# A change to a kernel

A Trainium2 kernel in raw Bass. Each change is traced through the code before it is run; then its result is given, and at the end why.

## The inputs

From the reference program:

~~~python
kernel_name = 'mk_decoder_postln_d1_seqx_r4_9b294b'
~~~

The reference program's inputs, by name, type and shape:

~~~text
x: float32 [4, 512, 256]
ctx_1024: float32 [4, 512, 256]
mask_Bx1x1xS2_ff0: float32 [4, 1, 1, 512]
L0_attn_Wq: float32 [256, 256]
L0_attn_bq: float32 [256]
L0_attn_Wk: float32 [256, 256]
L0_attn_bk: float32 [256]
L0_attn_Wv: float32 [256, 256]
L0_attn_bv: float32 [256]
L0_attn_Wg: float32 [256, 1]
L0_attn_bg: float32 [1]
L0_xattn_Wq: float32 [256, 256]
L0_xattn_bq: float32 [256]
L0_xattn_Wk: float32 [256, 256]
L0_xattn_bk: float32 [256]
L0_xattn_Wv: float32 [256, 256]
L0_xattn_bv: float32 [256]
L0_xattn_Wo: float32 [256, 256]
L0_xattn_bo: float32 [256]
L0_ffn_clip_x: float32 [1]
L0_ffn_clip_down: float32 [1]
L0_ffn_w_gate: float32 [704, 256]
L0_ffn_w_up: float32 [704, 256]
L0_ffn_w_down: float32 [256, 704]
~~~

## The kernel

This version passes the check below. Parts that the changes do not touch are left out, as marked.

~~~python
import math
from contextlib import ExitStack
import numpy as np
import concourse.bass as bass
from concourse import mybir
F32 = mybir.dt.float32
BF16 = mybir.dt.bfloat16
F16 = mybir.dt.float16
I32 = mybir.dt.int32
ALU = mybir.AluOpType
ACT = mybir.ActivationFunctionType
AX = mybir.AxisListType
P = 128
B, S, H = 4, 512, 256
NH, DH = 16, 16
I = 704
HC = H // P
CH = NH // HC
NT = S // P
GH = 4
NG = NH // GH
TG = GH * NT
VC = 32
IT = -(-I // P)
ISZ = [min(P, I - P * i) for i in range(IT)]
PARTS = 3
SPLIT_Q = (0, 1, 2, 0, 1, 0)
SPLIT_K = (0, 0, 0, 1, 1, 2)
SK = len(SPLIT_Q) * DH
# ... lines 30 to 41 stand in the diff
FT = B * S // P
TC = B * S // 512
STACK_DMAS = 2 * PARTS
class Step:
    def __init__(self, p1, shift, p2, norm, fetch, stacks):
        self.p1, self.shift, self.p2, self.norm, self.fetch, self.stacks = p1, shift, p2, norm, fetch, stacks
        self.items = [[] for _ in range(TG)]
def expand(task):
    what, rest = task[0], task[1:]
    if what in ("q", "k"):
        jobs = [(what, *rest, c) for c in range(HC)]
        return [j for job in jobs for j in (job, ("middle", *job), ("low", *job))]
    if what == "v":
        return [(what, *rest, i) for i in range(NT // 2)]
    if what == "gate":
# ... lines 57 to 64 stand in the diff
        return [("x1", *rest, t) for t in range(NT)] + [("x1T", *rest, c) for c in range(HC)]
    if what == "wo":
        return [("c2T", *rest, c) for c in range(HC)] \
            + [("wo", *rest, i) for i in range(NT // 2)] \
            + [("x2stats", *rest, t) for t in range(NT)]
    if what == "ln2":
        return [("x2", *rest, t) for t in range(NT)] + [("x2max", *rest)]
    if what == "wprep":
        jobs = [("wscale", *rest)]
        if rest[0] < 2:
            return jobs + [("wround", *rest, it) for it in range(IT)] + [("wturn", *rest, c) for c in range(HC)]
        return jobs + [("wround", *rest, c) for c in range(HC)] + [("wturn", *rest, i) for i in range(3)]
    return [task]
# ... lines 78 to 80 left out
    return job[0] in ("q", "k", "v", "wo") or job[0] == "gate" and job[2] == 0
def make_plan():
    groups = [("s", 0, g) for g in range(NG)]
# ... lines 84 to 87 left out
    def add(group=None, tasks=(), at=(), fetch=(), stacks=None):
        p1 = None if group is None else groups.index(group)
        last = steps[-1] if steps else None
        if stacks is None:
            stacks = [p1 + 1] if p1 is not None and p1 + 1 < len(groups) else []
        s = Step(p1, last and last.p1, last and last.shift, last and last.p2, list(fetch), list(stacks))
        if s.shift is not None:
# ... lines 95 to 102 stand in the diff
            jobs, after = expand(task), lo
            for k, job in enumerate(jobs):
                slot = max(after, min(hi, lo + k * (hi - lo + 1) // len(jobs)))
                if job[0] in BANK_JOBS:
                    near = [i for i in (LONG_SLOTS if long_job(job) else QUIET_SLOTS)
                            if slot <= i <= slot + 1 and not any(j[0] in BANK_JOBS for j in s.items[i])]
                    slot = near[0] if near else slot
                    after = min(slot + 1, TG - 1)
                s.items[slot].append(job)
        for slot in range(1, TG):
            if any(job[0] in BANK_JOBS for job in s.items[slot - 1]):
                continue
# ... lines 115 to 136 stand in the diff
        if more:
# ... lines 138 to 144 stand in the diff
            add(("c", b - 1, 2), tasks=[(7, 10, ("residual", b)), (13, 15, ("ln1", b))])
            add(("c", b - 1, 3), tasks=[(0, 4, ("q", "c", b)), (14, 14, ("x1bias", b))])
    add(("c", B - 1, 0), fetch=[("weights", 2)])
    add(("c", B - 1, 1), at=[(13, ("v", "c", B - 1, 0))])
    add(("c", B - 1, 2), at=[(4, ("v", "c", B - 1, 1))], tasks=[(8, 15, ("wo", B - 2))])
    add(("c", B - 1, 3), tasks=[(4, 12, ("ln2", B - 2))])
    add(tasks=[(2, 12, ("wprep", 2))])
    add()
    add(tasks=[(8, 15, ("wo", B - 1)), (15, 15, ("ln2", B - 1))])
    return groups, steps
PEN_OPS = 7
PROLOGUE = expand(("gate", 0)) \
    + [("q", "s", 0, 0), ("middle", "q", "s", 0, 0), ("low", "q", "s", 0, 0),
# ... lines 158 to 165 stand in the diff
    groups, steps = make_plan()
    every = every_job(steps)
    every_set = set(every)
    unit = {job: n for n, job in enumerate(j for j in every if j[0] in BANK_JOBS)}
    qk_at = {job: n for n, job in enumerate(j for j in every if j[0] in ("q", "k"))}
    def last_self(b):
        return groups.index(("s", b, NG - 1))
    def last_cross(b):
        return groups.index(("c", b, NG - 1))
    with ExitStack() as whole:
        def sem(name):
            return whole.enter_context(nc.semaphore(name))
        ps = whole.enter_context(nc.psum_tensor("ps", [P, 8, 512], F32))
        MAX_BANKS, EXP_BANKS, PV_BANK, SIDE_BANKS = (0, 1), (2, 3, 4), 5, (6, 7)
        parts_d = {(x, w): nc.dram_tensor(f"parts_{x}{w}", (B, HC, PARTS, DH, CH, S), BF16, kind="Internal").ap()
                   for x in "qk" for w in "sc"}
        def sb(name, shape, dt, ctx=whole):
# ... lines 183 to 189 stand in the diff
        upT = sb("upT", [P, HC, I], BF16)
        downT = sb("downT", [P, IT, H], BF16)
# ... lines 192 to 205 left out
        att = ExitStack()
# ... lines 207 to 215 left out
        mask_col = sb("mask_col", [P, B, NT], F32, att)
        QS = sb("QS", [P, RING, GH, S], BF16, att)
        KS = sb("KS", [P, RING, GH, S], BF16, att)
        xT = sb("xT", [P, HC, S], F32, att)
        cT = sb("cT", [P, HC, S], F32, att)
# ... lines 221 to 237 stand in the diff
        mx = sb("mx", [P, 2, NT, GH], F32, att)
        mrest = sb("mrest", [P, NT, GH], F32, att)
        mparts = sb("mparts", [P, NT, PARTS, GH], BF16, att)
        own_rows = sb("own_rows", [VC, GH], BF16, att)
        mT = sb("mT", [PARTS * GH, S], BF16, att)
        oT = sb("oT", [P, S], F32, att)
# ... lines 244 to 246 left out
        x1T = sb("x1T", [P, HC, S], F32, att)
        c2T = sb("c2T", [P, HC, S], F32, att)
# ... lines 249 to 255 stand in the diff
        ffn = ExitStack()
        h_all = sb("h_all", [P, IT, B * S], F32, ffn)
        h_int = sb("h_int", [P, IT, B * S], BF16, ffn)
# ... lines 259 to 267 left out
        loaded = {n: sem("loaded_" + n) for n in ("gate", "qk", "v", "rest", "xT", "cT", "xres0", "xres1", "mask0", "mask1")}
# ... lines 269 to 272 left out
        side_free = [sem("side_bank_free0"), sem("side_bank_free1")]
        parts_made = [sem("parts_made0"), sem("parts_made1")]
        parts_stored = [sem("parts_stored0"), sem("parts_stored1")]
        pool_step = sem("pool_step")
        dve_step = sem("vector_step")
# ... lines 278 to 284 stand in the diff
        own_rows_made = sem("own_rows_made")
        shift_made = sem("shift_parts_made")
        shift_loaded = sem("shift_in_stack")
        exp_scores = sem("scores_for_exp")
        exp_done = sem("exp_done")
# ... lines 290 to 292 left out
        gates_made = sem("gates_made")
        diagonals_made = sem("gate_diagonals_made")
# ... lines 295 to 302 stand in the diff
        x1_biased = sem("x1_biased")
        x2_made = sem("x2_made")
# ... lines 305 to 331 left out
        def bank(u):
            return ps[:, SIDE_BANKS[u % 2], :]
        def bank_bf(u):
            return bank(u).bitcast(BF16)
        def before(eng, u):
            if u >= 2:
                eng.wait_ge(side_free[u % 2], u // 2)
        def full(eng, u):
            eng.wait_ge(side_full[u % 2], u // 2 + 1)
        def used(eng, *units):
            for bank_no in (0, 1):
                mine = [u // 2 + 1 for u in units if u % 2 == bank_no]
                if mine:
                    eng.wait_ge(side_free[bank_no], max(mine))
        def strip(t):
# ... lines 347 to 364 stand in the diff
            return mask_rest[:, b - 1, :] if b else mask_row0[:, :]
        def by_pool(n):
# ... lines 367 to 369 left out
        def hidden(eng, n):
            if by_pool(n):
                eng.wait_ge(h_pool_made, pools(n + 1))
            else:
                eng.wait_ge(h_made, n + 1 - pools(n + 1))
        block = whole.enter_context(nc.Block())
        @block.sync
        def _(sp):
            def rows(w):
                return w.rearrange("(c p) n -> p c n", p=P)
            for what, pairs in (("gate", [(xT[:, :, :], rows(a["xT"][0])), (wg[:, :], a["Wg"]), (bg[:, :], a["bg"])]),
# ... lines 381 to 383 left out
                for dst, src in pairs:
                    sp.dma_start(dst, src).then_inc(loaded[what], 16)
            def store_parts(jobs):
                for job in jobs:
                    if job[0] == "low":
                        what, kind, b, c = job[1:]
                        w = qk_at[job[1:]]
                        sp.wait_ge(parts_made[w % 2], w // 2 + 1)
                        sp.dma_start(parts_d[(what, kind)][b, c].rearrange("a d h n -> (d h) a n"),
                                     parts[:, w % 2, :, :]).then_inc(parts_stored[w % 2], 16)
            def load_stack(n):
                kind, b, g = groups[n]
                for x in "qk":
                    w = qk_at[(x, kind, b, g // 2)]
                    sp.wait_ge(parts_stored[w % 2], 16 * (w // 2 + 1))
                if n >= RING:
                    sp.wait_ge(exp_scores, TG * (n - RING + 1))
                slot, h = n % RING, GH * (g % 2)
# ... lines 402 to 415 left out
            for dst, src in [(W["kc"][:, :, :], rows(a["Wkc"])), (W["qc"][:, :, :], rows(a["Wqc"])),
# ... lines 417 to 419 left out
                sp.dma_start(dst, src).then_inc(loaded["rest"], 16)
            def load_weight(n):
                src = a[("w_gate", "w_up", "w_down")[n]]
# ... lines 423 to 426 left out
                else:
                    sp.dma_start(w_raw[n][:, 0:IT - 1, :], rows(src[0:P * (IT - 1), :])).then_inc(w_loaded[n], 16)
                    sp.dma_start(w_raw[n][0:ISZ[-1], IT - 1, :], src[P * (IT - 1):I, :]).then_inc(w_loaded[n], 16)
            def fetch(what, b):
                if what == "xT":
                    used(sp, *units_of(("v", "s", b - 1)))
                    sp.dma_start(xT[:, :, :], rows(a["xT"][b])).then_inc(loaded["xT"], 16)
                elif what == "cT":
                    if b:
                        used(sp, *units_of(("v", "c", b - 1)))
                    sp.dma_start(cT[:, :, :], rows(a["cT"][b])).then_inc(loaded["cT"], 16)
                elif what == "xres":
                    if b >= 2:
                        sp.wait_ge(x2_made, b - 1)
                    sp.dma_start(x1[:, b % 2, :, :], a["x"][b].rearrange("(t p) n -> p t n", p=P))\
                        .then_inc(loaded[f"xres{b % 2}"], 16)
                elif what == "mask":
                    sp.dma_start(mask_row0[:, :], a["mask_rows"][0]).then_inc(loaded["mask0"], 16)
                elif what == "masks":
                    sp.dma_start(mask_rest[:, :, :], a["mask_rows"][1:B].rearrange("b p n -> p b n"))\
                        .then_inc(loaded["mask1"], 16)
# ... lines 448 to 458 stand in the diff
            for s in steps:
                jobs = [job for slot in s.items for job in slot]
                urgent = any(("low", x, groups[n][0], groups[n][1], groups[n][2] // 2) in jobs
# ... lines 462 to 470 left out
            for tc in range(TC):
                sp.wait_ge(y_made, tc + 1)
                sp.dma_start(out[tc * 512:(tc + 1) * 512, :].rearrange("(t p) n -> p t n", p=P),
                             y[:, tc, :, :]).then_inc(out_stored[tc % 2], 16)
            sp.wait_ge(out_stored[0], 16 * (TC // 2))
            sp.wait_ge(out_stored[1], 16 * (TC // 2))
        @block.gpsimd
        def _(pool):
            g = nc.gpsimd
            made = 0
            def const(ins):
                nonlocal made
                made += 1
                ins.then_inc(consts, 1)
                pool.wait_ge(consts, made)
# ... lines 486 to 490 left out
            for part in range(PARTS):
                const(g.affine_select(out=own_rows[:, :], in_=own_rows[:, :], compare_op=ALU.not_equal, fill=1.0,
                                      base=-GH * part, pattern=[[-1, GH]], channel_multiplier=1))
            const(g.memset(ident_f[:, :], 0.0))
# ... lines 495 to 501 stand in the diff
            chain = norms = 0
            def inverse_deviation():
# ... lines 504 to 513 left out
                pool.wait_ge(pool_step, chain)
            def multiply(n, i):
# ... lines 516 to 524 stand in the diff
                    w = qk_at[job]
                    used(pool, unit[job])
                    if w:
                        pool.wait_ge(parts_made[(w - 1) % 2], (w - 1) // 2 + 1)
                    g.tensor_tensor(rest[:, :], proj[:, w % 2, :], parts[:, w % 2, 0, :], ALU.subtract)\
                        .then_inc(rest_made, 1)
                elif job[0] == "low":
                    w = qk_at[job[1:]]
                    pool.wait_ge(middle_made, w + 1)
                    g.tensor_tensor(parts[:, w % 2, 2, :], rest[:, :], parts[:, w % 2, 1, :], ALU.subtract)\
                        .then_inc(parts_made[w % 2], 1)
                elif job[0] in ("x1stats", "x2stats") and job[2] == NT - 1:
                    inverse_deviation()
                elif job[0] == "x1bias":
                    used(pool, *[unit[("x1T", job[1], c)] for c in range(HC)])
                    pool.wait_ge(loaded["rest"], 16 * 8)
                    rows = x1[:, job[1] % 2, :, :]
                    g.tensor_tensor(rows, rows, bias_o[:, :].unsqueeze(1).broadcast_to((P, NT, H)), ALU.add)\
# ... lines 543 to 553 stand in the diff
                    pool.wait_ge(up_made, k + 1)
                    g.tensor_tensor(h_all[0:m, it, tc * 512:(tc + 1) * 512], ups[0:m, k % 2, :],
                                    silu[0:m, n % SILUS, :], ALU.mult).then_inc(h_pool_made, 1)
            for tc in range(TC):
# ... lines 558 to 566 left out
                g.tensor_tensor(shift_y[:, k, :], mv[:, k, :, 0], rstd[:, k, :], ALU.mult).then_inc(pool_step, 1)
                chain += 1
                pool.wait_ge(pool_step, chain)
                g.tensor_tensor(shift_y[:, k, :], shift_y[:, k, :], minus_one[:, :], ALU.mult).then_inc(shift_y_made, 1)
        @block.scalar
        def _(act):
            s_ = nc.scalar
            def copy_out(dst, src, u):
                return s_.activation(dst, src, ACT.Copy).then_inc(side_free[u % 2], 1)
            def do(job):
# ... lines 577 to 579 left out
                if what in ("q", "k"):
                    kind, b, c = job[1:]
# ... lines 582 to 587 left out
                    for dst in (proj[:, w % 2, :], parts[:, w % 2, 0, :]):
                        ins = s_.activation(dst, bank(u), ACT.Identity, bias=bias_qk[:, col, c:c + 1],
                                            scale=SCALE if what == "q" else 1.0)
                    ins.then_inc(side_free[u % 2], 1)
                elif what == "middle":
                    w = qk_at[job[1:]]
                    act.wait_ge(rest_made, w + 1)
                    s_.activation(parts[:, w % 2, 1, :], rest[:, :], ACT.Copy).then_inc(middle_made, 1)
                elif what == "gate":
                    b, i = job[1:]
                    if b:
                        act.wait_ge(pen_made, b)
                    if i == 0:
                        s_.activation(z_col[:, :], bank(u)[:, 0:NT], ACT.Exp, bias=bg[:, :], scale=-1.0)\
                            .then_inc(side_free[u % 2], 1)
                    else:
                        copy_out(z_row[:, :], bank(u), u)
                elif what == "reach":
                    if job[1]:
# ... lines 607 to 631 stand in the diff
                    copy_out(c2T[:, job[2], :], bank(u), u)
                elif what == "m":
# ... lines 634 to 642 left out
                elif what == "oT":
# ... lines 644 to 647 left out
                    s_.activation(oT[:, :], ps[:, PV_BANK, :], ACT.Copy).then_inc(o_copied, 1)
# ... lines 649 to 657 left out
            def exponential(n, i):
                kind, b, g = groups[n]
                T = TG * n + i
                act.wait_ge(exp_scores, T + 1)
                if i % GH == 0 and T >= NP:
                    act.wait_ge(pv_done, (T - NP) // GH + 1)
# ... lines 664 to 666 left out
                s_.activation(probs[:, T % NP, :], ps[:, EXP_BANKS[T % 3], :], ACT.Exp, bias=bias)\
                    .then_inc(exp_done, 1)
            act.wait_ge(gate_ready, 1)
# ... lines 670 to 680 stand in the diff
            def take_x(c):
                act.wait_ge(xq_turned, c + 1)
                s_.activation(xqT[:, :, c * 512:(c + 1) * 512],
# ... lines 684 to 687 left out
            for n in range(IT * TC):
# ... lines 689 to 696 left out
                if by_pool(n):
# ... lines 698 to 700 left out
                    s_.activation(ups[0:m, k % 2, :], ps[0:m, 2 * (n % 4) + 1, :], ACT.Copy,
                                  scale=f_scale[0:m, IT + it:IT + it + 1]).then_inc(up_made, 1)
# ... lines 703 to 711 left out
            for tc in range(TC):
                act.wait_ge(shift_y_made, tc + 1)
                act.wait_ge(rstd_made, B * 2 + tc + 1)
# ... lines 715 to 720 left out
        def _(dve):
# ... lines 722 to 724 left out
            def leave(ins):
                nonlocal chain
                chain += 1
                ins.then_inc(dve_step, 1)
# ... lines 729 to 732 left out
                    settled = chain
            def link(ins):
# ... lines 735 to 760 stand in the diff
                full(dve, u)
                if n:
                    used(dve, unit[("norm", n - 1)])
                o = bank(u).rearrange("p (t j d) -> p t j d", t=NT, j=GH)
                link(v.reciprocal(rsum[:, :, :], o[:, :, :, DH]))
                v.tensor_tensor(
                    ctxt[kind][:, :, GH * DH * g:GH * DH * (g + 1)].rearrange("p t (j d) -> p t j d", j=GH),
                    o[:, :, :, 0:DH], rsum[:, :, :].unsqueeze(3).broadcast_to((P, NT, GH, DH)), ALU.mult)\
                    .then_inc(side_free[u % 2], 1)
# ... lines 770 to 788 left out
            def penalty(b, t, k):
                wi, zi, ri = w_col[:, t:t + 1], z_col[:, t:t + 1], reach[:, t:t + 1]
                if t == 0 and k == 0:
# ... lines 792 to 799 stand in the diff
                    leave(v.tensor_scalar(pen_a[:, :], pen_a[:, :], 0.0, wi, ALU.max, ALU.mult))
                elif k == 2:
                    leave(v.tensor_scalar(pen_b[:, :], z_row[:, :], wi, 1.0, ALU.add, ALU.min))
# ... lines 803 to 808 left out
                else:
# ... lines 810 to 812 left out
                    else:
                        ins.then_inc(pen_made, 1)
# ... lines 815 to 850 left out
            def do(job):
# ... lines 852 to 870 left out
                elif what == "own_rows":
                    dve.wait_ge(consts, 5 + PARTS)
# ... lines 873 to 875 left out
                elif what == "mask_col":
                    dve.wait_ge(loaded["rest"], 16 * 8)
# ... lines 878 to 881 left out
                elif what == "shift":
                    n, k = job[1:]
                    if k == 0:
                        dve.wait_ge(max_done, TG * (n + 1))
# ... lines 886 to 890 left out
                elif what == "v":
                    w, b, i = job[1:]
                    full(dve, u)
                    if b == 0:
                        dve.wait_ge(consts, N_CONSTS)
                        dve.wait_ge(loaded["v" if w == "s" else "rest"], 16 * (2 if w == "s" else 8))
                    if b:
                        last = (last_self if w == "s" else last_cross)(b - 1)
                        dve.wait_ge(pv_done, NT * last + 2 * i + 2)
                    v.tensor_tensor(V[w][:, 2 * i:2 * i + 2, :, 0:DH],
# ... lines 901 to 916 stand in the diff
                        dve.wait_ge(loaded[f"xres{b % 2}"], 16 * (b // 2 + 1))
                        used(dve, *norms_of("s", b))
# ... lines 919 to 925 left out
                elif what == "mask":
                    dve.wait_ge(loaded[f"mask{job[1]}"], 16)
                    rows = mask_rest[:, :, :] if job[1] else mask_row0[:, :]
                    v.tensor_scalar(rows, rows, -1000000000.0, None, ALU.mult).then_inc(mask_made, 1)
                    dve.wait_ge(mask_made, job[1] + 1)
                elif what == "wo":
# ... lines 932 to 935 left out
                    v.tensor_tensor(rows, bank(u).rearrange("p (t n) -> p t n", t=2), rows, ALU.add)\
                        .then_inc(side_free[u % 2], 1)
# ... lines 938 to 953 left out
                elif job == ("wturn", 2, 2):
                    full(dve, u)
                    v.tensor_copy(down_row[:, :], bank(u)[:, 0:H]).then_inc(side_free[u % 2], 1)
            dve.wait_ge(loaded["gate"], 16 * 3)
            v.tensor_scalar(bg[:, :], bg[:, :], -1.0, None, ALU.mult).then_inc(gate_ready, 1)
            dve.wait_ge(consts, 4)
            link(v.tensor_copy(neg_abs[:, :], dist[:, :]))
            link(v.scalar_tensor_tensor(neg_abs[:, :], neg_abs[:, :], -1.0, neg_abs[:, :], ALU.mult, ALU.min))
            dve.wait_ge(loaded["qk"], 16 * 3)
            v.tensor_scalar(bias_qk[:, 0:3:2, :], bias_qk[:, 0:3:2, :], SCALE, None, ALU.mult).then_inc(biases, 1)
# ... lines 964 to 974 stand in the diff
                dve.wait_ge(f_bank, 2 * which + 1)
                link(v.tensor_reduce(scal[0:1, 2:3], ps[0:1, 6, 0:P], AX.X, ALU.max))
# ... lines 977 to 986 left out
            dve.wait_ge(x2_max, B)
# ... lines 988 to 997 left out
            v.tensor_scalar(f_scale[0:m, 2 * IT - 1:2 * IT], w_scale[0:m, 2 * IT - 1:2 * IT], scal[0:m, 5:6],
                            None, ALU.mult).then_inc(scales_made, 1)
# ... lines 1000 to 1041 left out
            for tc in range(TC):
                dve.wait_ge(down_full, tc + 1)
                rows = y[:, tc, :, :]
                ins = v.tensor_tensor(rows, ps[:, 2 * tc:2 * tc + 2, :].rearrange("p a (b n) -> p (a b) n", b=2),
# ... lines 1046 to 1064 left out
        def _(pe):
            mm, tr = nc.tensor.matmul, nc.tensor.transpose
            def do(job):
# ... lines 1068 to 1074 left out
                if what in ("q", "k"):
                    kind, b, c = job[1:]
                    src = (x1T if what == "q" else cT) if kind == "c" else xT
                    if src is x1T:
                        used(pe, *[unit[("x1T", b, k)] for k in range(HC)])
                    elif src is cT:
                        pe.wait_ge(loaded["cT"], 16 * (b + 1))
                        pe.wait_ge(loaded["rest"], 16 * 8)
                    elif not b:
                        pe.wait_ge(loaded["qk"], 16 * 3)
                    else:
                        pe.wait_ge(loaded["xT"], 16 * b)
# ... lines 1087 to 1091 left out
                elif what == "v":
                    kind, b, i = job[1:]
# ... lines 1094 to 1096 left out
                elif what == "gate":
                    b, i = job[1:]
                    if b and i == 0:
                        pe.wait_ge(loaded["xT"], 16 * b)
# ... lines 1101 to 1104 left out
                                         start=k == 0, stop=k == HC - 1)
                    else:
                        pe.wait_ge(diagonals_made, b + 1)
# ... lines 1108 to 1118 stand in the diff
                    turn(u, [x1[:, b % 2, t, c * P:(c + 1) * P] for t in range(NT)])
                elif what == "c2T":
                    b, c = job[1:]
# ... lines 1122 to 1127 left out
                elif what == "m":
                    pe.wait_ge(shift_made, job[1] + 1)
                    for t in range(NT):
# ... lines 1131 to 1138 stand in the diff
                elif what == "wturn":
                    n, i = job[1:]
                    pe.wait_ge(w_quantised, n + 1)
# ... lines 1142 to 1158 left out
            def turn(u, tiles):
                for i, x in enumerate(tiles):
                    ins = tr(bank(u)[:, i * P:(i + 1) * P], x, ident_f[:, :])
                ins.then_inc(side_full[u % 2], 1)
# ... lines 1163 to 1169 left out
            def max_tile(n, i):
                j, t, slot = i // NT, i % NT, n % RING
                if i == 0:
                    pe.wait_ge(stack_loaded[slot], 16 * STACK_DMAS * (n // RING + 1))
                if TG * n + i >= 2:
                    pe.wait_ge(max_done, TG * n + i - 1)
                mm(ps[:, MAX_BANKS[i % 2], :], QS[0:SK, slot, j, t * P:(t + 1) * P], KS[0:SK, slot, j, :],
                   start=True, stop=True).then_inc(max_scores, 1)
            def exp_tile(n, i):
                kind, b, g = groups[n]
                kt, j, slot, T = i // GH, i % GH, n % RING, TG * n + i
                if i == 0:
# ... lines 1182 to 1200 stand in the diff
                if kt == 0 and half == 0:
                    if n:
# ... lines 1203 to 1210 stand in the diff
                    ins = mm(ps[VC * j:VC * (j + 1), PV_BANK, q], V[kind][:, kt, GH * g + j, :],
                             probs[:, (T + j) % NP, q], start=kt == 0 and half == 0,
                             stop=kt == NT - 1 and half == 1)
                if half:
                    ins.then_inc(pv_done, 1)
            pe.wait_ge(loaded["gate"], 16 * 3)
# ... lines 1217 to 1219 left out
            pe.wait_ge(consts, N_CONSTS)
            max_tile(0, 0)
            max_tile(0, 1)
            for s in steps:
                for i in range(TG):
                    if s.p1 is not None and TG * s.p1 + i + 2 < TG * len(groups):
# ... lines 1226 to 1233 stand in the diff
                pe.wait_ge(f_top, 2 * which + 1)
                tr(ps[0:1, 6, 0:P], scal[:, 1:2], ident_f[:, :]).then_inc(f_bank, 1)
                pe.wait_ge(f_top, 2 * which + 2)
                mm(ps[:, 7, 0:1], ones_f[0:1, :], scal[0:1, 4:5], start=True, stop=True).then_inc(f_bank, 1)
# ... lines 1238 to 1264 left out
            for tc in range(TC):
                pe.wait_ge(h_clipped, len(H_GROUPS) * (tc + 1))
                for q in range(NT):
                    o = ps[:, 2 * tc + q // 2, (q % 2) * H:(q % 2 + 1) * H]
                    for it in range(IT):
                        m = ISZ[it]
                        col = (NT * tc + q) * P
# ... lines 1272 to 1278 stand in the diff
    x = np.asarray(inputs["x"])
    ctx = np.asarray(inputs["ctx_1024"])
    mask = np.asarray(inputs["mask_Bx1x1xS2_ff0"])
# ... lines 1282 to 1312 left out
~~~

## The check

Each version is built for the chip and then run in the instruction-level simulator with its race detector on. The run must end, and the outputs must be finite and agree with the reference within bounds. A version can fail by a data race, a semaphore race, a deadlock, NaN or inf, wrong values, a read of memory that it has not written, or a refusal by the build. The simulator fills memory that was never written with NaN and refuses most reads of bytes that still belong to an earlier tile.

## Change 1, to the kernel above

~~~diff
--- before.py
+++ after.py
@@ -30,12 +30,12 @@
 SM = SK + PARTS * GH
 SILUS = 4
 RING = 4
-MUL_KT = (0, 2)
+BY_DVE = 3
+HEADROOM = 40.0
 DVE_LAG, ACT_LAG, POOL_LAG = 2, 0, 1
-NP = 8
+NP = 12
 QMAX = 127.0
 MAGIC = 12582912.0
-LN_SHIFT = 43
 EPS = 1e-5
 LOW = -3.0e38
 SCALE = 1.0 / math.sqrt(DH)
@@ -57,8 +57,8 @@
         return [("gate", *rest, 0), ("gates", *rest), ("diagonals", *rest), ("gate", *rest, 1), ("reach", *rest)]
     if what == "pens":
         return [("pen", rest[0], t, k) for t in rest[1] for k in range(PEN_OPS)]
-    if what == "lpB":
-        return [("lpB", *rest, kt) for kt in range(NT)]
+    if what == "penT":
+        return [("penT", *rest, kt) for kt in range(NT)]
     if what == "residual":
         return [("x1sum", *rest, t) for t in range(NT)] + [("x1stats", *rest, t) for t in range(NT)]
     if what == "ln1":
@@ -95,8 +95,9 @@
             at = [(0, ("shift", s.shift, 0)), (0, ("shift", s.shift, 1)), (1, ("shift", s.shift, 2)),
                   (1, ("shift", s.shift, 3)), (5, ("m", s.shift)), (6, ("load_m", s.shift))] + list(at)
         if s.norm is not None:
-            at = [(1, ("last_context", s.norm, 0)), (2, ("last_context", s.norm, 1)), (2, ("oT", s.norm)),
-                  (4, ("norm", s.norm))] + list(at)
+            at = [(0, ("late_context", s.norm, NT - 2, 0)), (1, ("late_context", s.norm, NT - 2, 1)),
+                  (4, ("late_context", s.norm, NT - 1, 0)), (5, ("late_context", s.norm, NT - 1, 1)),
+                  (5, ("oT", s.norm)), (7, ("norm", s.norm))] + list(at)
         for slot, job in at:
             s.items[slot].append(job)
         for lo, hi, task in tasks:
@@ -115,22 +116,22 @@
             s.items[slot - 1] += [("half", *job) for job in s.items[slot] if long_job(job)]
         steps.append(s)
     add(("s", 0, 0), stacks=[2, 3], fetch=[("xT", 1), ("cT", 0), ("xres", 0), ("mask", 0), ("xres", 1), ("masks", 1)],
-        tasks=[(1, 4, ("v", "s", 0)), (6, 15, ("lpB", 0))])
-    add(("s", 0, 1), stacks=[], at=[(15, ("mask_col",))], tasks=[(0, 5, ("gate", 1)), (4, 15, ("q", "s", 1)), (7, 15, ("pens", 1, (0,)))])
+        tasks=[(1, 4, ("v", "s", 0)), (0, 13, ("pens", 0, range(NT)))])
+    add(("s", 0, 1), stacks=[], at=[(15, ("mask_col",))], tasks=[(0, 3, ("penT", 0)), (4, 9, ("gate", 1)), (6, 15, ("q", "s", 1)), (11, 15, ("pens", 1, (0,)))])
     add(("s", 0, 2), stacks=[], tasks=[(1, 11, ("k", "s", 1)), (0, 15, ("pens", 1, (1, 2)))])
-    add(("s", 0, 3), at=[(14, ("ln", 1))], tasks=[(0, 13, ("pens", 1, (3,)))])
+    add(("s", 0, 3), tasks=[(0, 13, ("pens", 1, (3,)))])
     add(("s", 1, 0), tasks=[(1, 11, ("k", "c", 0)), (8, 14, ("v", "c", 0))])
-    add(("s", 1, 1), at=[(4, ("lpB", 1, 0)), (8, ("lpB", 1, 1)), (12, ("lpB", 1, 2)), (13, ("v", "s", 1, 0))])
-    add(("s", 1, 2), at=[(0, ("lpB", 1, 3)), (4, ("v", "s", 1, 1))], fetch=[("xT", 2)], tasks=[(6, 9, ("residual", 0)), (12, 15, ("ln1", 0))])
+    add(("s", 1, 1), at=[(4, ("penT", 1, 0)), (8, ("penT", 1, 1)), (12, ("penT", 1, 2)), (13, ("v", "s", 1, 0))])
+    add(("s", 1, 2), at=[(0, ("penT", 1, 3)), (4, ("v", "s", 1, 1))], fetch=[("xT", 2)], tasks=[(6, 9, ("residual", 0)), (12, 15, ("ln1", 0))])
     add(("s", 1, 3), tasks=[(1, 6, ("q", "c", 0)), (7, 8, ("mask", 0)), (8, 14, ("gate", 2))])
     add(("c", 0, 0), fetch=[("cT", 1)], tasks=[(0, 15, ("pens", 2, (0, 1)))])
     add(("c", 0, 1), tasks=[(2, 13, ("q", "s", 2)), (0, 15, ("pens", 2, (2, 3)))])
     add(("c", 0, 2), tasks=[(0, 10, ("k", "s", 2)), (8, 15, ("residual", 1))])
-    add(("c", 0, 3), at=[(0, ("ln", 2))], tasks=[(5, 14, ("v", "s", 2)), (15, 15, ("mask", 1)), (0, 0, ("x1bias", 0)), (2, 13, ("ln1", 1))])
+    add(("c", 0, 3), tasks=[(5, 14, ("v", "s", 2)), (15, 15, ("mask", 1)), (0, 0, ("x1bias", 0)), (2, 13, ("ln1", 1))])
     for b in range(2, B):
         more = b < B - 1
         add(("s", b, 0), tasks=[(1, 12, ("q", "c", b - 1)), (14, 14, ("x1bias", b - 1))], fetch=[("xT", b + 1)] if more else [])
-        add(("s", b, 1), tasks=[(0, 10, ("k", "c", b - 1)), (7, 15, ("lpB", b))])
+        add(("s", b, 1), tasks=[(0, 10, ("k", "c", b - 1)), (9, 15, ("penT", b))])
         add(("s", b, 2), tasks=[(6, 14, ("v", "c", b - 1))]
             + ([(0, 6, ("gate", b + 1)), (8, 15, ("pens", b + 1, (0,)))] if more else []))
         add(("s", b, 3), fetch=[("cT", b)] + ([] if more else [("weights", 0)]), tasks=[(0, 9, ("wo", b - 2)), (12, 15, ("ln2", b - 2))])
@@ -138,7 +139,7 @@
             add(("c", b - 1, 0), fetch=[("xres", b)], tasks=[(0, 15, ("pens", b + 1, (1, 2)))])
             add(("c", b - 1, 1), tasks=[(2, 13, ("q", "s", b + 1)), (0, 15, ("pens", b + 1, (3,)))])
             add(("c", b - 1, 2), tasks=[(0, 10, ("k", "s", b + 1)), (8, 15, ("residual", b))])
-            add(("c", b - 1, 3), at=[(0, ("ln", b + 1))], tasks=[(5, 14, ("v", "s", b + 1)), (2, 13, ("ln1", b))])
+            add(("c", b - 1, 3), tasks=[(5, 14, ("v", "s", b + 1)), (2, 13, ("ln1", b))])
         else:
             add(("c", b - 1, 0), fetch=[("xres", b), ("weights", 1)], tasks=[(2, 13, ("k", "c", b)), (2, 15, ("wprep", 0))])
             add(("c", b - 1, 1), tasks=[(2, 15, ("wprep", 1))])
@@ -158,8 +159,8 @@
        ("k", "s", 0, 0), ("middle", "k", "s", 0, 0), ("low", "k", "s", 0, 0),
        ("q", "s", 0, 1), ("middle", "q", "s", 0, 1), ("low", "q", "s", 0, 1),
        ("k", "s", 0, 1), ("middle", "k", "s", 0, 1), ("low", "k", "s", 0, 1)] \
-    + expand(("pens", 0, range(NT))) + [("ln", 0), ("own_rows",)]
-BANK_JOBS = ("q", "k", "v", "gate", "lpB", "x1T", "c2T", "wo", "wturn", "m", "norm")
+    + [("own_rows",)]
+BANK_JOBS = ("q", "k", "v", "gate", "penT", "x1T", "c2T", "wo", "wturn", "m", "norm")
 def every_job(steps):
     return PROLOGUE + [job for s in steps for slot in s.items for job in slot]
 def decoder_layer(nc, a, out):
@@ -183,7 +184,6 @@
             return ctx.enter_context(nc.sbuf_tensor(name, shape, dt))
         ident_f = sb("ident_f", [P, P], F32)
         ident_b = sb("ident_b", [P, P], BF16)
-        ident_h = sb("ident_h", [P, P], F16)
         ones_f = sb("ones_f", [P, P], F32)
         x2 = sb("x2", [P, FT, H], F32)
         gateT = sb("gateT", [P, HC, I], BF16)
@@ -221,17 +221,13 @@
         proj = sb("proj", [P, 2, S], F32, att)
         rest = sb("rest", [P, S], F32, att)
         parts = sb("parts", [P, 2, PARTS, S], BF16, att)
-        z_row = sb("z_row", [P, S], F32, att)
+        pen_rows = sb("pen_rows", [P, 3, S], F32, att)
+        z_row, pen_a, pen_b = (pen_rows[:, i, :] for i in range(3))
         z_col = sb("z_col", [P, NT], F32, att)
         w_col = sb("w_col", [P, NT], F32, att)
         reach = sb("reach", [P, NT], F32, att)
         pen = sb("pen", [P, NT, S], F32, att)
-        pen_a = sb("pen_a", [P, S], F32, att)
-        pen_b = sb("pen_b", [P, S], F32, att)
-        lp = sb("lp", [P, NT, S], F32, att)
-        lpT_hi = sb("lpT_hi", [P, NT - len(MUL_KT), S], F16, att)
-        lpT_lo = sb("lpT_lo", [P, NT - len(MUL_KT), S], F16, att)
-        penT = sb("penT", [P, len(MUL_KT), S], F32, att)
+        penT = sb("penT", [P, NT, S], F32, att)
         V = {w: sb("v_" + w, [P, NT, NH, VC], F32, att) for w in "sc"}
         probs = sb("probs", [P, NP, S], F32, att)
         unused = sb("unused", [P, 2, S], BF16, att)
@@ -249,7 +245,7 @@
         mask_rest = sb("mask_rest", [P, B - 1, S], F32, att)
         w_int = sb("w_int", [P, IT, H], BF16, att)
         w_diag = dist[:, 0:H].bitcast(F32).rearrange("p (c n) -> p c n", c=HC)
-        w_raws = [t[:, :, :].rearrange("p a b -> p (a b)") for t in (pen, lp)] \
+        w_raws = [pen[:, :, :].rearrange("p a b -> p (a b)"), pen_rows[:, :, :].rearrange("p a b -> p (a b)")] \
             + [V["s"][:, :, :, :].rearrange("p a b c -> p (a b c)")]
         w_raw = [r[:, 0:IT * H].rearrange("p (a b) -> p a b", a=IT) for r in w_raws[0:2]]
         att.close()
@@ -278,7 +274,8 @@
         stack_loaded = [sem(f"stack_loaded{i}") for i in range(RING)]
         rest_made = sem("rest_made")
         middle_made = sem("middle_parts_made")
-        pen_applied = sem("penalties_applied")
+        pen_applied = sem("penalties_applied_by_gpsimd")
+        pen_applied_v = sem("penalties_applied_by_vector")
         gate_ready = sem("gate_weights_ready")
         max_scores = sem("scores_for_max")
         max_done = sem("max_done")
@@ -295,8 +292,6 @@
         reach_exp = sem("reach_exp")
         reach_made = sem("reach_made")
         pen_made = sem("penalties_made")
-        lp_made = sem("log_penalties_made")
-        lp_hi_made = sem("penalty_high_parts")
         x1_made = sem("x1_made")
         var_made = sem("variances_made")
         rstd_made = sem("inverse_deviations_made")
@@ -347,18 +342,17 @@
             return neg_abs[:, (NT - 1 - t) * P:(NT - 1 - t) * P + S]
         def norms_of(kind, b):
             return [unit[("norm", groups.index((kind, b, g)))] for g in range(NG)]
-        log_kt = [kt for kt in range(NT) if kt not in MUL_KT]
-        def logs(b, kt):
-            return len(log_kt) * b + log_kt.index(kt) + 1
-        def multiplied(n, kt):
-            before_n = sum(k == "s" for k, _, _ in groups[:n])
-            return GH * (len(MUL_KT) * before_n + MUL_KT.index(kt) + 1)
+        def key_tiles(n, kt):
+            return NT * sum(k == "s" for k, _, _ in groups[:n]) + kt + 1
+        def penalised(eng, n, kt):
+            eng.wait_ge(pen_applied, (GH - 1) * key_tiles(n, kt))
+            eng.wait_ge(pen_applied_v, key_tiles(n, kt))
         slots = [(s, i) for s in steps for i in range(TG)]
         def slots_behind(lag):
             for k in range(len(slots) + lag):
                 s, i = slots[k] if k < len(slots) else (None, None)
                 before_s, before_i = slots[k - lag] if k >= lag else (None, None)
-                yield s, i, before_s.items[before_i] if before_s else []
+                yield s, i, before_s, before_i
         def units_of(t):
             return [unit[job] for job in expand(t) if job in unit]
         def mask_row(b):
@@ -448,11 +442,9 @@
                 else:
                     n = b
                     if n == 0:
-                        used(sp, *units_of(("lpB", B - 1)))
-                        sp.wait_ge(lp_made, B)
+                        used(sp, *units_of(("penT", B - 1)))
                     elif n == 1:
-                        used(sp, *units_of(("lpB", B - 1)))
-                        sp.wait_ge(max_done, TG * (last_self(B - 1) + 1))
+                        sp.wait_ge(pen_made, B)
                     else:
                         sp.wait_ge(pv_done, NT * (last_self(B - 1) + 1))
                     load_weight(n)
@@ -495,7 +487,6 @@
             const(g.affine_select(out=ident_f[:, :], in_=ident_f[:, :], compare_op=ALU.not_equal, fill=1.0,
                                   base=0, pattern=[[-1, P]], channel_multiplier=1))
             const(g.tensor_copy(ident_b[:, :], ident_f[:, :]))
-            const(g.tensor_copy(ident_h[:, :], ident_f[:, :]))
             for w in "sc":
                 const(g.memset(V[w][:, :, :, :], 0.0))
                 const(g.memset(V[w][:, :, :, DH:DH + 1], 1.0))
@@ -516,9 +507,9 @@
                 T = TG * n + i
                 kt = i // GH
                 if groups[n][2] == 0 and i % GH == 0:
-                    used(pool, unit[("lpB", groups[n][1], kt)])
+                    used(pool, unit[("penT", groups[n][1], kt)])
                 pool.wait_ge(exp_done, T + 1)
-                g.tensor_tensor(probs[:, T % NP, :], probs[:, T % NP, :], penT[:, MUL_KT.index(kt), :], ALU.mult)\
+                g.tensor_tensor(probs[:, T % NP, :], probs[:, T % NP, :], penT[:, kt, :], ALU.mult)\
                     .then_inc(pen_applied, 1)
             def do(job):
                 if job[0] in ("q", "k"):
@@ -543,11 +534,12 @@
                         .then_inc(x1_biased, 1)
             for job in PROLOGUE:
                 do(job)
-            for s, i, items in slots_behind(POOL_LAG):
-                if s is not None and s.p2 is not None and groups[s.p2][0] == "s" and i // GH in MUL_KT:
+            for s, i, late, at in slots_behind(POOL_LAG):
+                if s is not None and s.p2 is not None and groups[s.p2][0] == "s" and i % GH != BY_DVE:
                     multiply(s.p2, i)
-                for job in items:
-                    do(job)
+                if late is not None:
+                    for job in late.items[at]:
+                        do(job)
             for n in range(IT * TC):
                 if by_pool(n):
                     it, tc, m, k = n // TC, n % TC, ISZ[n // TC], pools(n)
@@ -607,25 +599,11 @@
                         act.wait_ge(pen_made, job[1])
                     act.wait_ge(gates_made, job[1] + 1)
                     s_.activation(reach[:, :], w_col[:, :], ACT.Exp, scale=math.log(S - 2.0)).then_inc(reach_exp, 1)
-                elif what == "ln":
-                    b = job[1]
-                    act.wait_ge(pen_made, b + 1)
-                    if b:
-                        act.wait_ge(max_done, TG * (last_self(b - 1) + 1))
-                        used(act, *units_of(("lpB", b - 1))[2:])
-                    s_.activation(lp[:, :, :], pen[:, :, :], ACT.Ln, scale=2.0 ** LN_SHIFT).then_inc(lp_made, 1)
-                elif what == "lpB":
+                elif what == "penT":
                     b, kt = job[1:]
                     if b:
-                        if kt in MUL_KT:
-                            act.wait_ge(pen_applied, multiplied(last_self(b - 1), kt))
-                        else:
-                            act.wait_ge(exp_scores, TG * last_self(b - 1) + GH * (kt + 1))
-                    if kt in MUL_KT:
-                        s_.activation(penT[:, MUL_KT.index(kt), :], bank(u), ACT.Copy, scale=2.0 ** LN_SHIFT)\
-                            .then_inc(side_free[u % 2], 1)
-                    else:
-                        s_.activation(lpT_hi[:, log_kt.index(kt), :], bank(u), ACT.Copy).then_inc(lp_hi_made, 1)
+                        penalised(act, last_self(b - 1), kt)
+                    copy_out(penT[:, kt, :], bank(u), u)
                 elif what == "x1T":
                     copy_out(x1T[:, job[2], :], bank(u), u)
                 elif what == "c2T":
@@ -670,11 +648,12 @@
             for job in PROLOGUE:
                 do(job)
             act.wait_ge(loaded["rest"], 16 * 8)
-            for s, i, items in slots_behind(ACT_LAG):
+            for s, i, late, at in slots_behind(ACT_LAG):
                 if s is not None and s.p2 is not None:
                     exponential(s.p2, i)
-                for job in items:
-                    do(job)
+                if late is not None:
+                    for job in late.items[at]:
+                        do(job)
             s_.activation(sig[:, :], clips[:, :], ACT.Exp, scale=-1.0).then_inc(f_exp, 1)
             act.wait_ge(f_exp, 1)
             s_.activation(table_call[:, :], clips[:, :], ACT.Silu).then_inc(table_ready, 1)
@@ -735,26 +714,34 @@
                 leave(ins)
                 settle()
             def shift_part(n, k):
-                m = mx[:, n % 2, :, :]
+                m, room = mx[:, n % 2, :, :], HEADROOM if groups[n][0] == "s" else 0.0
                 if k == 0:
-                    leave(v.tensor_scalar(mparts[:, :, 0, :], m, -1.0, None, ALU.mult))
+                    leave(v.tensor_scalar(mparts[:, :, 0, :], m, -1.0, room, ALU.mult, ALU.add))
                 elif k == 1:
                     leave(v.scalar_tensor_tensor(mrest[:, :, :], m, -1.0, mparts[:, :, 0, :], ALU.mult, ALU.subtract))
                 elif k == 2:
-                    leave(v.tensor_copy(mparts[:, :, 1, :], mrest[:, :, :]))
+                    leave(v.tensor_scalar(mparts[:, :, 1, :], mrest[:, :, :], room, None, ALU.add))
                 else:
-                    v.tensor_tensor(mparts[:, :, 2, :], mrest[:, :, :], mparts[:, :, 1, :], ALU.subtract)\
-                        .then_inc(shift_made, 1)
+                    v.scalar_tensor_tensor(mparts[:, :, 2, :], mrest[:, :, :], room, mparts[:, :, 1, :],
+                                           ALU.add, ALU.subtract).then_inc(shift_made, 1)
+            def multiply(n, i):
+                T, kt = TG * n + i, i // GH
+                if groups[n][2] == 0:
+                    used(dve, unit[("penT", groups[n][1], kt)])
+                dve.wait_ge(exp_done, T + 1)
+                v.tensor_tensor(probs[:, T % NP, :], probs[:, T % NP, :], penT[:, kt, :], ALU.mult)\
+                    .then_inc(pen_applied_v, 1)
             def row_max(n, i):
                 kind, b, g = groups[n]
                 j, t = i // NT, i % NT
-                if kind == "s" and g == 0 and i == 0:
-                    dve.wait_ge(lp_made, b + 1)
                 dve.wait_ge(max_scores, TG * n + i + 1)
-                v.tensor_tensor_reduce(out=unused[:, i % 2, :], in0=ps[:, MAX_BANKS[i % 2], :],
-                                       in1=lp[:, t, :] if kind == "s" else mask_row(b),
-                                       scale=1.0, scalar=LOW, op0=ALU.add, op1=ALU.max,
-                                       accum_out=mx[:, n % 2, t, j:j + 1]).then_inc(max_done, 1)
+                if kind == "s":
+                    v.tensor_reduce(mx[:, n % 2, t, j:j + 1], ps[:, MAX_BANKS[i % 2], :], AX.X, ALU.max)\
+                        .then_inc(max_done, 1)
+                else:
+                    v.tensor_tensor_reduce(out=unused[:, i % 2, :], in0=ps[:, MAX_BANKS[i % 2], :], in1=mask_row(b),
+                                           scale=1.0, scalar=LOW, op0=ALU.add, op1=ALU.max,
+                                           accum_out=mx[:, n % 2, t, j:j + 1]).then_inc(max_done, 1)
             def normalise(n):
                 kind, b, g = groups[n]
                 u = unit[("norm", n)]
@@ -792,8 +779,7 @@
                     dve.wait_ge(reach_made, b + 1)
                     used(dve, unit[("gate", b, 1)])
                     if b:
-                        dve.wait_ge(lp_made, b)
-                        used(dve, *[unit[("lpB", b - 1, kt)] for kt in MUL_KT])
+                        used(dve, *units_of(("penT", b - 1)))
                 if k == 0:
                     leave(v.tensor_scalar(pen_a[:, :], z_row[:, :], -1.0, wi, ALU.mult, ALU.add))
                 elif k == 1:
@@ -901,16 +887,6 @@
                                     bank(u).rearrange("p (t h d) -> p t h d", t=2, h=NH),
                                     bias_v[w][:, :].rearrange("p (h d) -> p h d", h=NH).unsqueeze(1)
                                     .broadcast_to((P, 2, NH, DH)), ALU.add).then_inc(side_free[u % 2], 1)
-                elif what == "lpB":
-                    b, kt = job[1:]
-                    if kt in MUL_KT:
-                        return
-                    dve.wait_ge(lp_hi_made, logs(b, kt))
-                    if b:
-                        dve.wait_ge(exp_scores, TG * last_self(b - 1) + GH * (kt + 1))
-                    k = log_kt.index(kt)
-                    v.tensor_tensor(lpT_lo[:, k, :], bank(u), lpT_hi[:, k, :], ALU.subtract)\
-                        .then_inc(side_free[u % 2], 1)
                 elif what == "x1sum":
                     b, t = job[1:]
                     if t == 0:
@@ -964,11 +940,14 @@
             for job in PROLOGUE:
                 do(job)
             v.memset(amax[:, :], 0.0)
-            for s, i, items in slots_behind(DVE_LAG):
+            for s, i, late, at in slots_behind(DVE_LAG):
                 if s is not None and s.p1 is not None:
                     row_max(s.p1, i)
-                for job in items:
-                    do(job)
+                if late is not None:
+                    if late.p2 is not None and groups[late.p2][0] == "s" and at % GH == BY_DVE:
+                        multiply(late.p2, at)
+                    for job in late.items[at]:
+                        do(job)
             def whole_max(cols, which, dst):
                 link(v.tensor_reduce(scal[:, 0:1], amax[:, cols], AX.X, ALU.max))
                 v.tensor_copy(scal[:, 1:2], scal[:, 0:1]).then_inc(f_top, 1)
@@ -1108,11 +1087,10 @@
                         ins = mm(bank(u), ones_f[:, :], pen_a[:, :], start=True, stop=True)
                     if not half:
                         ins.then_inc(side_full[u % 2], 1)
-                elif what == "lpB":
+                elif what == "penT":
                     b, kt = job[1:]
-                    pe.wait_ge(lp_made, b + 1)
-                    src = pen if kt in MUL_KT else lp
-                    turn(u, [src[:, t, kt * P:(kt + 1) * P] for t in range(NT)])
+                    pe.wait_ge(pen_made, b + 1)
+                    turn(u, [pen[:, t, kt * P:(kt + 1) * P] for t in range(NT)])
                 elif what == "x1T":
                     b, c = job[1:]
                     pe.wait_ge(x1_made, b + 1)
@@ -1131,8 +1109,8 @@
                         ins = tr(bank_bf(u)[0:PARTS * GH, t * P:(t + 1) * P],
                                  mparts[:, t, :, :].rearrange("p a b -> p (a b)"), ident_b[:, :])
                     ins.then_inc(side_full[u % 2], 1)
-                elif what == "last_context":
-                    context(job[1], NT - 1, job[2])
+                elif what == "late_context":
+                    context(*job[1:])
                 elif what == "norm":
                     pe.wait_ge(o_copied, job[1] + 1)
                     turn(u, [oT[:, t * P:(t + 1) * P] for t in range(NT)])
@@ -1182,19 +1160,10 @@
                     pe.wait_ge(shift_loaded, 16 * (n + 1))
                     if n == 0:
                         pe.wait_ge(own_rows_made, 1)
-                logged = kind == "s" and kt not in MUL_KT
-                if logged and g == 0 and j == 0:
-                    used(pe, unit[("lpB", b, kt)])
                 if T >= 3:
                     pe.wait_ge(exp_done, T - 2)
-                o = ps[:, EXP_BANKS[T % 3], :]
-                ins = mm(o, KS[0:SM, slot, j, kt * P:(kt + 1) * P], QS[0:SM, slot, j, :],
-                         start=True, stop=not logged)
-                if logged:
-                    k = log_kt.index(kt)
-                    mm(o, ident_h[:, :], lpT_hi[:, k, :], start=False, stop=False)
-                    ins = mm(o, ident_h[:, :], lpT_lo[:, k, :], start=False, stop=True)
-                ins.then_inc(exp_scores, 1)
+                mm(ps[:, EXP_BANKS[T % 3], :], KS[0:SM, slot, j, kt * P:(kt + 1) * P], QS[0:SM, slot, j, :],
+                   start=True, stop=True).then_inc(exp_scores, 1)
             def context(n, kt, half):
                 kind, b, g = groups[n]
                 q = slice(half * S // 2, (half + 1) * S // 2)
@@ -1203,8 +1172,8 @@
                         pe.wait_ge(o_copied, n)
                 used(pe, unit[("v", kind, b, kt // 2)])
                 T = TG * n + GH * kt
-                if kind == "s" and kt in MUL_KT:
-                    pe.wait_ge(pen_applied, multiplied(n, kt))
+                if kind == "s":
+                    penalised(pe, n, kt)
                 else:
                     pe.wait_ge(exp_done, T + GH)
                 for j in range(GH):
@@ -1226,8 +1195,8 @@
                         max_tile(s.p1 + (i + 2) // TG, (i + 2) % TG)
                     if s.p2 is not None:
                         exp_tile(s.p2, i)
-                        if i % GH >= 2 and i > GH:
-                            context(s.p2, i // GH - 1, i % GH - 2)
+                        if i % GH < 2 and i >= 2 * GH:
+                            context(s.p2, i // GH - 2, i % GH)
                     for job in s.items[i]:
                         do(job)
             def move_max(which):
@@ -1272,7 +1241,7 @@
                         ins = mm(o, h_int[0:m, it, col:col + P], downT[0:m, it, :], start=it == 0, stop=it == IT - 1)
                 ins.then_inc(down_full, 1)
 H_GROUPS = ((0, 3), (3, IT - 1), (IT - 1, IT))
-N_CONSTS = 12 + PARTS
+N_CONSTS = 11 + PARTS
 def kernel(**inputs):
     import concourse.bacc as bacc
     from concourse.bass_utils import run_bass_kernel_spmd
~~~

### Trace

1. The diff, in order.
- Constants: `MUL_KT` and `LN_SHIFT` go, `BY_DVE = 3` and `HEADROOM = 40.0` come, `NP` 8 to 12 (`probs` slots).
- `expand`: `lpB` becomes `penT`, one job per key tile.
- `make_plan`: late contexts at slots 0, 1, 4, 5; `oT` moves from 2 to 5; `norm` from 4 to 7. `pens 0` enters step 0, `penT 0` step 1, and the `ln` jobs go.
- `PROLOGUE` loses pens and ln; `BANK_JOBS` is renamed.
- Buffers: `ident_h`, `lp`, `lpT_*` go; `pen_rows` holds `z_row`, `pen_a`, `pen_b`; `penT` has four tiles; `w_raws[1]` lies on `pen_rows`.
- Semaphores: `pen_applied_v` is added, `lp_made` and `lp_hi_made` are removed; helpers `key_tiles`, `penalised`; `slots_behind` yields step and slot.
- SP: the weight waits change. GpSimd: multiplies three heads of four. ACT: `penT` copies. DVE: shift parts, `multiply`, `row_max` without penalty. PE: transposes, contexts two tiles late, one matmul in `exp_tile`.
- `N_CONSTS` 12 to 11 plus `PARTS`.

2. Constants and space. One `const(...)` is removed (`ident_h`), and `N_CONSTS` falls by one with it. Per partition, `probs` grows 4 × 2 KiB and `penT` 2 × 2 KiB, while `lp` gives back 8 KiB, `lpT_hi` and `lpT_lo` 2 KiB each, and `ident_h` 256 B. The net is slightly smaller. `w_raws[1]` offers 3 × 512 = 1536 elements and needs `IT*H` = 6 × 256 = 1536, an exact fit.

3. Shift parts. For a self group, part 0 = bf16(-m + 40), `mrest` = -m - part 0 ≈ -40 + e, part 1 = bf16(`mrest` + 40) = bf16(e), part 2 the remainder. The sum is -m + 40. For a cross group `room` is 0.0. The writers are on DVE, the first three with `leave`, and the last op increments `shift_made`. The values close; exp tops near e^40 ≈ 2.4e17, within fp32.

4. Multiplication counts. GpSimd multiplies i % 4 in {0, 1, 2}, DVE i % 4 = 3. Key tile kt of group n needs 3·key_tiles and 1·key_tiles. For n = 3, kt = 0: `key_tiles` = 4·3 + 1 = 13, so 39 and 13. Each is an in-order count of one engine, and the two engines touch different `probs` slots T % 12. Slot reuse in `exponential` waits `pv_done` ≥ (T - 12)//4 + 1; at T = 68 that is 15, the third context of group 3. Does PE read before DVE has multiplied? `context` calls `penalised(pe, n, kt)`, which closes it.

5. `penT` lifetimes. `penT(0)` is in step 1 and first read in step 2, when group 0 is `p2`. Readers wait on `unit[("penT", ...)]`. Rewriting at b = 1 waits `penalised(act, last_self(0), kt)`. Does ACT block for ever at step 5 slot 4? It wants DVE's multiply of (3,3), which DVE issues two slots late after `row_max(5,5)`; PE issued that max tile in its slot 3 without needing the blocked ACT work. It closes.

6. Weight loads. For n = 1 `sp.wait_ge(pen_made, B)` follows the last penalty op, the last reader of `pen_rows`. For n = 0 `used(sp, ...penT B-1)` follows the transposes that read `pen`. Both close.

7. The moved context and its consumers on DVE. `("v","s",1,1)` at step 6 slot 4 needs `pv_done` ≥ 4·3 + 2 + 2 = 16. Context (3,3,1) is now the slot 5 job of step 6. DVE stands at that job after `row_max(6,6)`; PE at slot 5 needs `max_done` ≥ 16·6 + 7 - 1 = 102, which is `row_max(6,5)`. It is met, and PE gets through slot 5. `penalised(pe, 3, 3)` needs DVE's multiply of (3,15), two slots after slot 15 of step 5, already issued. It closes.

8. The moved `norm` and its consumers. Steps are numbered by `add` calls: ("s",0,0..3) are 0 to 3, ("s",1,0) is 4, ("s",1,1) is 5, ("s",1,2) is 6. `Step(p1, last.p1, last.shift, last.p2, ...)` gives step 3 p1 = 3, step 4 shift = 3, step 5 p2 = 3, step 6 norm = 3. So `(7, ("norm", s.norm))` puts norm of group 3 in slot 7 of step 6.
That same step carries `tasks=[(6, 9, ("residual", 0)), ...]`. Its expansion is four `x1sum` then four `x1stats`, eight jobs; slot = 6 + k·4//8 gives 6, 6, 7, 7, 8, 8, 9, 9. `x1sum` is not in `BANK_JOBS`, so no shift applies: ("x1sum",0,0) lands in slot 6.

9. What does ("x1sum",0,0) wait for? In its `t == 0` branch: `used(dve, *norms_of("s", b))`. `norms_of("s", 0)` lists the norm units of groups 0 to 3, and `used` waits `side_free[bank_no]` ≥ u//2 + 1 for the largest of each bank, so group 3's unit is included. Who makes that increment? `normalise`, on DVE, through `.then_inc(side_free[u % 2], 1)` after the multiply. DVE walks `for job in late.items[at]` slot by slot, so slot 6 precedes slot 7, and the wait stands in front of the only instruction that satisfies it.

10. Could another unit raise that count? Units alternate banks, and PE's `before` holds unit u + 2 until `side_free[u % 2]` reaches u//2 + 1. So later units of the bank cannot be freed before norm 3. In the earlier plan norm sat in slot 4 and the order was right. DVE therefore stops for good; `max_done` stops, PE stops on it, and the rest follow. The Trainium skill page on hangs lists an unsatisfiable set of semaphore waits among the usual causes.

11. The other residuals. `residual 1` in step 10 begins at slot 8, after norm 7 in slot 7. `residual 3` in step 26 begins at slot 7, appended after the `at` jobs, so norm 23 comes first. `wo` for B-2 and B-1 starts at slot 8. Only step 6 has the reversed order.

12. Weighing. The new producers, counts and lifetimes close before step 6, and no race was found ahead of it. In step 6 DVE waits on its own later `norm`, on every schedule. The forecast is a deadlock there.

Verdict before the run: it deadlocks (chance of passing: 4 in 100).

### Result

The version deadlocked.

~~~text
DeadlockException: Deadlock detected!
simulate(): machine quiescent with 19 timeline(s) still parked — deadlock:
  core 0 I-1476: parked on SemWait { wait: SyncWait { sync_type: semaphore, id: 139, ant_name: Some("scores_for_exp"), wait_mode: sem_ge_imm, wait_value: Some(74), wait_reg: None }, receive_overhead_ns: 8 }
  core 0 I-167: parked on SemWait { wait: SyncWait { sync_type: semaphore, id: 119, ant_name: Some("parts_made0"), wait_mode: sem_ge_imm, wait_value: Some(6), wait_reg: None }, receive_overhead_ns: 0 }
  core 0 I-3576: parked on SemWait { wait: SyncWait { sync_type: semaphore, id: 118, ant_name: Some("side_bank_free1"), wait_mode: sem_ge_imm, wait_value: Some(19), wait_reg: None }, receive_overhead_ns: 7 }
  core 0 I-6413: parked on SemWait { wait: SyncWait { sync_type: semaphore, id: 135, ant_name: Some("max_done"), wait_mode: sem_ge_imm, wait_value: Some(106), wait_reg: None }, receive_overhead_ns: 29 }
[cut]
~~~

## Trying a fix

Step 9 of the trace found it. I-3576, parked on side_bank_free1 for 19, fits ("x1sum", 0, 0); max_done 106 is max_tile(6, 11), scores_for_exp 74 is exponential(4, 9). The residual must follow slot 7's norm; moving its start preserves the late contexts.

~~~diff
--- before.py
+++ after.py
@@ -123,5 +123,5 @@
     add(("s", 1, 0), tasks=[(1, 11, ("k", "c", 0)), (8, 14, ("v", "c", 0))])
     add(("s", 1, 1), at=[(4, ("penT", 1, 0)), (8, ("penT", 1, 1)), (12, ("penT", 1, 2)), (13, ("v", "s", 1, 0))])
-    add(("s", 1, 2), at=[(0, ("penT", 1, 3)), (4, ("v", "s", 1, 1))], fetch=[("xT", 2)], tasks=[(6, 9, ("residual", 0)), (12, 15, ("ln1", 0))])
+    add(("s", 1, 2), at=[(0, ("penT", 1, 3)), (4, ("v", "s", 1, 1))], fetch=[("xT", 2)], tasks=[(7, 9, ("residual", 0)), (12, 15, ("ln1", 0))])
     add(("s", 1, 3), tasks=[(1, 6, ("q", "c", 0)), (7, 8, ("mask", 0)), (8, 14, ("gate", 2))])
     add(("c", 0, 0), fetch=[("cT", 1)], tasks=[(0, 15, ("pens", 2, (0, 1)))])
~~~

The eight residual jobs now fall in slots 7, 7, 7, 8, 8, 8, 9, 9. The at jobs are appended first, so norm precedes x1sum in slot 7. Residual jobs take no side bank, so units and counts stay, and ln1 still starts at 12. Space is unchanged. The remaining risk lies in later steps that the deadlock hid, and in values: the row maximum now ignores the penalty, with only HEADROOM against underflow. Chance of passing: 85 in 100.

The patched version passed the check.

The pass confirms that `x1sum` behind `norm` in slot 7 lets DVE run on, and the check finds no second fault behind it; the patched version was not run on a chip. The patch cures the fault and adds no wait. It gives up only the residual's start in slot 6, with the same eight jobs in three slots. By the code, `norm` in slot 6 would also precede `x1sum`; that was not run.

## Why change 1 failed

The rule is in the code: DVE runs `for job in late.items[at]` in program order, so a wait on DVE must not stand before the DVE instruction that alone can satisfy it. Before the change, the same slot 6 was safe because norm sat in slot 4.

A chip would hang too: the semaphores are explicit, and the Trainium skill states that VectorE's queue is strict FIFO.

The trace in hindsight. The forecast before the first run was right. Steps 8 and 9 decided it. Step 10's claim that no other unit can raise the count holds: unit 39 needs bank 1 at 19 through `before`. The result settles where DVE stops: 105 maxima done means its slot 6 jobs, as traced. Recounts agree: 39 and 13 in step 4, 16 and 102 in step 7, slots 6, 6, 7, 7, 8, 8, 9, 9 in step 8. Step 11's placing of `residual 3` behind norm 23 in slot 7 is borne out: the patched version leaves that line alone and passes.

To carry over. When a change moves a job to a later slot of a static plan, list every job that waits for its increment and check that none stands earlier in program order on the engine that makes it, or on an engine whose later work that increment needs.
